# A change to a kernel

A Trainium2 kernel in raw Bass. Each change is traced through the code before it is run; then its result is given, and at the end why.

## The inputs

The reference program's inputs, by name, type and shape:

~~~text
x: float32 [64, 32, 512]
cond_128: float32 [64, 128]
fside_S_0: float32 [32]
L0_cond_W0: float32 [128, 128]
L0_cond_b0: float32 [128]
L0_cond_W1: float32 [128, 128]
L0_cond_b1: float32 [128]
L0_cond_W2: float32 [128, 8]
L0_cond_b2: float32 [8]
L0_cond_weight: float32 [8, 32, 32, 1]
L0_cond_bias_k: float32 [8, 32]
L0_attn_in_proj_w: float32 [10304, 512]
L0_attn_conv_weight: float32 [6144, 4]
L0_attn_conv_bias: float32 [6144]
L0_attn_dt_bias: float32 [64]
L0_attn_A_log: float32 [64]
L0_attn_D: float32 [64]
L0_attn_norm_weight: float32 [4096]
L0_attn_out_proj_w: float32 [512, 4096]
L0_cond2_weight: float32 [32, 8, 9]
L0_cond2_c_weight: float32 [32, 128]
L0_ffn_weight: float32 [512, 512]
L0_ffn_bias: float32 [512]
L0_ffn_centroids: float32 [64, 512]
L0_ffn_assignments: int32 [512]
~~~

## The kernel

This version passes the check below. Parts that the changes do not touch are left out, as marked.

~~~python
from contextlib import ExitStack
import concourse.bass as bass
from concourse import mybir
from concourse.alu_op_type import AluOpType as ALU
F32 = mybir.dt.float32
FR = mybir.dt.float32r
I32 = mybir.dt.int32
ACT = mybir.ActivationFunctionType
AX = mybir.AxisListType
NT = 16
NS = 32
XP = 520
# ... lines 13 to 19 stand in the diff
        self.items, self.book = [], book
    def wait(self, kind, key):
        self.items.append(("wait", kind, key))
    def op(self, fn, kind=None, key=None, step=1):
        if kind is not None:
            events = self.book.setdefault(kind, {})
            assert key not in events, (kind, key)
            events[key] = (len(events) + 1) * step
        self.items.append(("op", fn, kind, step))
    def emit(self, eng, sems):
        seen = {}
        for it in self.items:
            if it[0] == "wait":
                v = self.book[it[1]][it[2]]
                if seen.get(it[1], 0) < v:
                    eng.wait_ge(sems[it[1]], v)
                    seen[it[1]] = v
            else:
# ... lines 38 to 45 stand in the diff
            return ctx.enter_context(nc.sbuf_tensor(name, shape, dt))
        acc = sb("acc", [128, NT, XP])
        xh = sb("xh", [128, 4, 1024], FR)
        xl = sb("xl", [128, 4, 1024], FR)
        wh = sb("wh", [128, 10, 512], FR)
        wl = sb("wl", [128, 10, 512], FR)
        oh = sb("oh", [128, 4, 512], FR)
        ol = sb("ol", [128, 4, 512], FR)
        yh = sb("yh", [128, 2, 512], FR)
        yl = sb("yl", [128, 2, 512], FR)
        uf = sb("uf", [128, 128], FR)
        avh = yh[:, :, :].rearrange("p b t -> p (b t)")
        avl = yl[:, :, :].rearrange("p b t -> p (b t)")
        ah = sb("ah", [128, 8, 64], FR)
# ... lines 60 to 63 left out
        rw = sb("rw", [128, RW, 512])
        ro = sb("ro", [128, RO, 512])
        pb = sb("pb", [128, 2, 512])
        cb = sb("cb", [128, 2, 512])
        big = sb("big", [128, 9216])
        xs = big[:, 0:2048].rearrange("p (j t) -> p j t", j=4)
        gate = big[:, 2048:4096].rearrange("p (j t) -> p j t", j=4)
        xsd = big[:, 4096:6144].rearrange("p (j t) -> p j t", j=4)
# ... lines 72 to 74 left out
        dtx = sb("dtx", [128, 2, 512])
        Lt = sb("Lt", [128, 1024])
        gmt = sb("gmt", [128, 2, 128])
        y = sb("y", [128, 2, 512])
        yq = sb("yq", [128, 512])
        yg = sb("yg", [128, 512])
# ... lines 81 to 84 left out
        mh = sb("mh", [128, 2])
        C = sb("C", [128, C_END])
        P = sb("P", [128, P_END])
        AW = sb("AW", [128, NT, 32])
        agb = sb("agb", [64, 32])
        bd = sb("bd", [128, 128])
# ... lines 91 to 99 stand in the diff
        PS = ctx.enter_context(nc.psum_tensor("PS", [128, 8, 512], F32))
        PP, PT, PG, PY, PO = (0, 1), 2, 3, (4, 5), (6, 7)
        book = {}
        pe, act, dve, pool, sp = (Queue(book) for _ in range(5))
        ident = C[:, C_ID:C_ID + 128]
        f = lambda a: a.bitcast(F32)
        def bc(a, *shape):
            return a.to_broadcast(list(shape))
        sp.op(lambda e: e.dma_start(gin_t, gin), "ld_g", 0, 16)
        sp.op(lambda e: e.dma_start(C[:, :], cst), "ld_c", 0, 16)
        sp.op(lambda e: e.dma_start(P[:, :], prm), "ld_p", 0, 16)
        wb = pb[:, 0, 0:256].rearrange("p (o k) -> p o k", o=32)
        b2t, bkt = sm[:, 0:8], pb[0:8, 1, 0:32]
        sp.op(lambda e: e.dma_start(b2t, b2), "ld_b2", 0, 16)
# ... lines 114 to 119 stand in the diff
        def load_w(u, m):
            q = 10 * u + m
            if q >= RW:
                qq = q - RW
                sp.wait("w_lo", (qq // 10, qq % 10))
                sp.wait("w_hi", (qq // 10, qq % 10))
            sp.op(lambda e: e.dma_start(rw[:, q % RW, :], w_in[(10 * (u % 8) + m)]), f"ld_w{q % RW}", (u, m), 16)
        def load_o(u, j):
            q = 4 * u + j
            if q >= RO:
                qq = q - RO
# ... lines 131 to 145 stand in the diff
            if u >= 1:
                act.wait("proj", (2 * u - 1, m))
            act.op(lambda e: e.copy(wh[:, m, :], rw[:, q % RW, :]), "w_hi", (u, m))
        def split_w_lo(u, m):
            q = 10 * u + m
            pool.wait("w_hi", (u, m))
            pool.op(lambda e: e.tensor_tensor(wl[:, m, :], rw[:, q % RW, :], f(wh[:, m, :]), ALU.subtract), "w_lo", (u, m))
        def split_o_hi(u, j):
            q, c = 4 * u + j, P_NW + 4 * (u % 8) + j
            act.wait(f"ld_o{q % RO}", (u, j))
            if u >= 1:
                act.wait("O", (2 * u - 1, 3))
            act.op(lambda e: e.mul(oh[:, j, :], ro[:, q % RO, :], P[:, c:c + 1]), "o_hi", (u, j))
# ... lines 159 to 172 left out
        W0, W1, eT, W2 = gin_t[:, 0:128], gin_t[:, 128:256], gin_t[:, 256:320], gin_t[:, 320:328]
# ... lines 174 to 188 left out
        dve.op(lambda e: e.tensor_tensor(lg, PS[0:64, PT, 0:8], b2t, ALU.add), "sx", 0)
        dve.wait("sx", 0)
        dve.op(lambda e: e.tensor_reduce(nm1, lg, AX.X, ALU.max, negate=True), "sx", 1)
        act.wait("sx", 1)
# ... lines 193 to 195 left out
        dve.wait("sx", 2)
        dve.op(lambda e: e.tensor_scalar(att, eb, rc1, None, ALU.mult), "sx", 3)
        dve.wait("sx", 3)
# ... lines 199 to 202 left out
        pe.wait("sx", 4)
# ... lines 204 to 209 left out
        dve.op(lambda e: e.tensor_copy(big[:, 4096:4224], PS[:, PY[0], 0:128]), "mx", 0)
        dve.wait("mix", 1)
        dve.op(lambda e: e.tensor_copy(attT, PS[0:8, PY[1], 0:64]), "mx", 1)
        pe.wait("mx", 1)
        pe.op(lambda e: e.matmul(PS[0:64, PG, 64:96], attT, bkt, start=True, stop=True), "mix", 2)
        dve.wait("mix", 2)
        dve.op(lambda e: e.tensor_copy(agb[:, :], PS[0:64, PG, 64:96]), "mx", 2)
        dve.wait("ld_wb", 0)
        dve.wait("mx", 0)
        for c in range(4):
            tmp = big[:, 1024 * c:1024 * c + 1024].rearrange("p (t o k) -> p t o k", t=4, o=32)
            dve.op(lambda e, c=c, tmp=tmp: e.tensor_tensor(
                tmp, bc(attr[:, 4 * c:4 * c + 4, :].rearrange("p t (o k) -> p t o k", o=1), 128, 4, 32, 8),
# ... lines 223 to 228 stand in the diff
        act.op(lambda e: e.activation(s4[64:128, 1:2], s4[64:128, 0:1], ACT.Exp), "rate", 0)
        dve.wait("rate", 0)
        dve.wait("sc", 3)
        dve.op(lambda e: e.tensor_scalar(scol[64:128, 0:1], s4[64:128, 1:2], -1.0, None, ALU.mult), "al", 1)
        act.wait("ld_wd", 0)
        act.op(lambda e: e.copy(wdh[:, :], cb[:, 0, :]), "wd", 0)
        dve.wait("wd", 0)
        dve.op(lambda e: e.tensor_tensor(wdl[:, :], cb[:, 0, :], f(wdh[:, :]), ALU.subtract), "wdl", 0)
        def X_dve(T):
            if T >= 1:
                dve.wait("X", T - 1)
            dve.wait("aw", T // 4)
            dve.op(lambda e: e.tensor_tensor(
                bd[:, :].rearrange("p (b o) -> p b o", b=4), bc(AW[:, T:T + 1, :], 128, 4, 32),
                bc(C[:, C_B4:C_B4 + 4].rearrange("p (b o) -> p b o", o=1), 128, 4, 32), ALU.mult), "bd", T)
            dve.wait("mx", 2)
            dve.op(lambda e: e.tensor_tensor(
                ab[:, :].rearrange("p (b o) -> p b o", b=4), bc(agb[:, :].rearrange("p (u o) -> p u o", u=1), 64, 4, 32),
                bc(C[0:64, C_ID + 4 * T:C_ID + 4 * T + 4].rearrange("p (b o) -> p b o", o=1), 64, 4, 32), ALU.mult), "ab", T)
        def X_pe(T, free):
# ... lines 249 to 253 left out
            for k in range(4):
                pe.op(lambda e, k=k: e.matmul(PS[:, PT, 128 * k:128 * k + 128], acc[:, T, 4 + 128 * k:132 + 128 * k],
                                              bd[:, :], start=True, stop=False))
                fn = lambda e, k=k: e.matmul(PS[:, PT, 128 * k:128 * k + 128], C[0:64, C_ONE:C_ONE + 128], ab[:, :],
                                             start=False, stop=True)
                pe.op(fn, "X", T) if k == 3 else pe.op(fn)
        def X_split(T, dst_h=None):
            a = 128 * (T % 8)
            src = PS[:, PT, :].rearrange("p (k t) -> p k t", k=4)
            act.wait("X", T)
            act.op(lambda e: e.copy(xh[:, :, a:a + 128], src), "xh", T)
            dve.wait("xh", T)
            dve.op(lambda e: e.tensor_tensor(xl[:, :, a:a + 128], src, f(xh[:, :, a:a + 128]), ALU.subtract), "xl", T)
        def D_pe(b):
# ... lines 268 to 270 left out
            pe.wait("xl", 4 * b + 3)
            n = 0
            for k in range(4):
                for w, v in ((wdh, xh), (wdh, xl), (wdl, xh)):
                    fn = lambda e, k=k, w=w, v=v, n=n: e.matmul(PS[:, PT, :], w[:, 128 * k:128 * k + 128], v[:, k, a:a + 512],
                                                                start=(n == 0), stop=(n == 11))
                    pe.op(fn, "D", b) if n == 11 else pe.op(fn)
                    n += 1
        v0, v1, v2, v3 = y[:, 0, :], y[:, 1, :], yq[:, :], yg[:, :]
        def D_chain(b, n=None):
            st = [0]
            def step(fn):
                dve.op(fn, "dch", (b, st[0]))
# ... lines 284 to 289 stand in the diff
                act.wait("yl", (n - 1, 3))
                act.wait("ys1", (n - 1, 3))
            act.op(lambda e: e.activation(v0, PS[:, PT, :], ACT.Identity, bias=P[:, P_DTB:P_DTB + 1]), "dv", b)
            dve.wait("dv", b)
            step(lambda e: e.scalar_tensor_tensor(out=v1, in0=v0, scalar=-1.0, in1=v0, op0=ALU.mult, op1=ALU.min))
# ... lines 295 to 297 left out
            step(lambda e: e.tensor_scalar(v1, v2, 2.0, None, ALU.add))
            step(lambda e: e.reciprocal(v3, v1))
            step(lambda e: e.tensor_tensor(v1, v2, v3, ALU.mult))
            step(lambda e: e.tensor_tensor(v2, v1, v1, ALU.mult))
# ... lines 302 to 309 left out
        def DT_pe(b, free):
            pe.wait("dsp", b)
            pe.wait("dv", b)
            for w in free:
                pe.wait(*w)
            for i in range(4):
                fn = lambda e, i=i: e.transpose(PS[:, PO[0], 128 * i:128 * i + 128], v1[:, 128 * i:128 * i + 128], ident)
                pe.op(fn, "DT", b) if i == 3 else pe.op(fn)
        def DT_split(b):
            a = 4 * (b % 2)
            src = PS[:, PO[0], :].rearrange("p (i c) -> p i c", i=4)
            act.wait("DT", b)
            act.op(lambda e: e.copy(dtt[:, a:a + 4, :], src[:, :, 0:64]), "dtt", b)
            act.op(lambda e: e.copy(ah[:, a:a + 4, :], src[:, :, 64:128]), "ah", b)
            dve.wait("ah", b)
            dve.op(lambda e: e.tensor_tensor(al[:, a:a + 4, :], src[:, :, 64:128], f(ah[:, a:a + 4, :]), ALU.subtract), "alo", b)
# ... lines 326 to 328 left out
        def proj(n, m):
# ... lines 330 to 332 left out
            pe.wait("w_lo", (u, m))
            pe.wait("xl", 4 * (2 * half + tb) + 3)
            if q >= 2:
                pe.wait("ev", divmod(q - 2, 10))
            bank = PP[q % 2]
            i = 0
            for k in range(4):
                for w, v in ((wh, xh), (wh, xl), (wl, xh)):
                    fn = lambda e, k=k, w=w, v=v, i=i: e.matmul(PS[:, bank, :], w[:, m, 128 * k:128 * k + 128],
# ... lines 342 to 344 left out
        def evac(n, m):
            half, g, tb = who(n)
            q = 10 * n + m
            bank = PP[q % 2]
            act.wait("proj", (n, m))
            if m < 6:
                z = 6 * n + m
                if z >= 2:
                    act.wait("tap", (*divmod(z - 2, 6), 2))
                    act.wait("silu", divmod(z - 2, 6))
                c = 6 * g + m
                if z == 0:
                    act.wait("mx", 1)
# ... lines 358 to 364 left out
            else:
                if n >= 1:
                    act.wait("yg", (n - 1, 3))
                act.op(lambda e: e.activation(gate[:, m - 6, :], PS[:, bank, :], ACT.Silu), "ev", (n, m))
        def taps(n, m):
            half, g, tb = who(n)
            z, c = 6 * n + m, 6 * g + m
            cv = cb[:, z % 2, :].rearrange("p (s t) -> p s t", t=32)
# ... lines 373 to 381 left out
        def silu(n, m):
            z = 6 * n + m
            act.wait("tap", (n, m, 2))
            if m < 2:
                if n >= 1:
                    act.wait("G", (n - 1, 3))
                dst = (Bs, Cs)[m]
            else:
                if n >= 1:
                    act.wait("T", (n - 1, 3))
                    act.wait("xsd", (n - 1, 3))
                dst = xs[:, m - 2, :]
            act.op(lambda e: e.activation(dst, cb[:, z % 2, :], ACT.Silu), "silu", (n, m))
        def xsd_op(n, j):
            half, g, tb = who(n)
            act.wait("silu", (n, 2 + j))
# ... lines 398 to 401 left out
        def av(n):
# ... lines 403 to 405 left out
            pool.wait("ah", b)
            pool.wait("alo", b)
# ... lines 408 to 414 left out
        def seg(n):
# ... lines 416 to 418 left out
            if n == 0:
                pe.wait("alo", 0)
            for r in range(2):
                if n >= 1:
                    pe.wait("acc", (n - 1, 2 + r))
# ... lines 424 to 426 left out
        def expo(n):
            for r in range(2):
                act.wait("seg", (n, r))
                if n >= 1:
                    act.wait("M", (n - 1, 3))
                act.op(lambda e, r=r: e.activation(Lt[:, 512 * r:512 * r + 512], PS[:, PO[r], :], ACT.Exp), "L", (n, r))
        def A(n, i):
            z, a = 4 * n + i, 128 * i
            if i == 0 and n in block_at:
                pe.wait("dv", block_at[n])
            for m in range(6):
                pe.wait("silu", (n, m))
            if z >= 1:
                pe.wait("dtx", divmod(z - 1, 4))
            if z == 0:
                pe.wait("alo", 0)
            for j in range(4):
                fn = lambda e, j=j: e.transpose(PS[:, PT, 128 * j:128 * j + 128], xs[:, j, a:a + 128], ident)
                pe.op(fn, "T", (n, i)) if j == 3 else pe.op(fn)
            pe.wait(*shared[0])
            shared[0] = ("Gm", (n, i))
            pe.op(lambda e: e.matmul(PS[:, PG, 128 * (i % 2):128 * (i % 2) + 128], Bs[:, a:a + 128], Cs[:, a:a + 128],
                                     start=True, stop=True), "G", (n, i))
        def A_dve(n, i):
            half, g, tb = who(n)
            z, r = 4 * n + i, i % 2
            dve.wait("T", (n, i))
            dve.wait("dtt", 2 * half + tb)
            if z >= 2:
                dve.wait("Y", divmod(z - 2, 4))
            dve.op(lambda e: e.tensor_tensor(
                dtx[:, r, :].rearrange("p (h c) -> p h c", h=8), PS[:, PT, :].rearrange("p (h c) -> p h c", h=8),
                bc(dtt[:, 4 * tb + i, 8 * g:8 * g + 8].rearrange("p (h o) -> p h o", o=1), 128, 8, 64), ALU.mult), "dtx", (n, i))
            dve.wait("G", (n, i))
            if z >= 2:
                dve.wait("M", divmod(z - 2, 4))
            dve.op(lambda e: e.tensor_tensor(gmt[:, r, :], PS[:, PG, 128 * r:128 * r + 128], C[:, C_GM:C_GM + 128], ALU.mult),
                   "Gm", (n, i))
        def M_dve(n, i):
            r = i % 2
            if i >= 2 or n >= 1:
                dve.wait("Y", divmod(4 * n + i - 2, 4))
            dve.wait("L", (n, i // 2))
            dve.wait("Gm", (n, i))
            dve.op(lambda e: e.tensor_tensor(
                Mb[:, r], bc(Lt[:, 256 * i:256 * i + 256].rearrange("p (h o t) -> p h o t", h=8, o=1), 128, 8, 4, 32),
                bc(gmt[:, r, :].rearrange("p (o q t) -> p o q t", o=1, q=4), 128, 8, 4, 32), ALU.mult), "M", (n, i))
        def Y(n, i):
            z, r = 4 * n + i, i % 2
            pe.wait("M", (n, i))
            pe.wait("dtx", (n, i))
            if z >= 2:
                pe.wait("y", divmod(z - 2, 4))
            for h in range(8):
                c = 64 * (h % 2)
                fn = lambda e, h=h, c=c: e.matmul(PS[c:c + 64, PY[r], 128 * (h // 2):128 * (h // 2) + 128],
                                                  dtx[:, r, 64 * h:64 * h + 64], Mb[:, r, h], start=True, stop=True)
                pe.op(fn, "Y", (n, i)) if h == 7 else pe.op(fn)
        def y_dve(n, i):
            z, r, a = 4 * n + i, i % 2, 128 * i
            dve.wait("Y", (n, i))
            for j in range(4):
                dve.wait("xsd", (n, j))
# ... lines 490 to 493 left out
            if z >= 2:
                dve.wait("yq", divmod(z - 2, 4))
                dve.wait("yg", divmod(z - 2, 4))
# ... lines 497 to 507 left out
        def y_act(n, i):
# ... lines 509 to 515 left out
            act.wait("yg", (n, i))
# ... lines 517 to 520 left out
        def y_pool(n, i):
            z, r = 4 * n + i, i % 2
            pool.wait("yq", (n, i))
# ... lines 524 to 530 left out
            pool.wait("yh", (n, i))
# ... lines 532 to 546 left out
        def rstd_pool(n, i):
# ... lines 548 to 550 left out
            if z >= 4:
                pool.wait("acc", divmod(z - 4, 4))
            pool.op(lambda e: e.tensor_tensor(rs[:, i:i + 1], vr[:, i:i + 1], mh[:, 0:1], ALU.pow), "rs", (n, i))
        def O(n, i):
            z, r, u = 4 * n + i, i % 2, n // 2
            pe.wait("yh", (n, i))
# ... lines 557 to 560 left out
            if i == 0 and n in block_at:
                pe.wait("ah", block_at[n])
                pe.wait("alo", block_at[n])
            if z >= 2:
                pe.wait("acc", divmod(z - 2, 4))
            q = 0
            for j in range(4):
                for v, w in ((yh, oh), (yh, ol), (yl, oh)):
                    fn = lambda e, j=j, v=v, w=w, q=q: e.matmul(PS[:, PO[r], :], v[:, r, 128 * j:128 * j + 128], w[:, j, :],
                                                                start=(q == 0), stop=(q == 11))
                    pe.op(fn, "O", (n, i)) if q == 11 else pe.op(fn)
                    q += 1
        def add_out(n, i):
            half, g, tb = who(n)
            T, r = 8 * half + 4 * tb + i, i % 2
            dve.wait("O", (n, i))
            dve.wait("rs", (n, i))
            dve.wait("X", T)
            if n >= 2 and g >= 1:
# ... lines 580 to 604 stand in the diff
            real, prev = n < NS, n >= 1
# ... lines 606 to 622 stand in the diff
                        rstd_dve(n - 1, m - 2)
# ... lines 624 to 636 stand in the diff
                    if m < 6:
                        taps(n, m)
                    if 1 <= m <= 6:
                        silu(n, m - 1)
                    if m == 6:
                        xsd_op(n, 0)
# ... lines 643 to 654 stand in the diff
                    if m == 5:
                        D_pe(b)
                        D_chain(b, n)
                if prev:
                    if m <= 2:
                        Y(n - 1, m + 1)
# ... lines 661 to 663 left out
                if real:
# ... lines 665 to 667 left out
                    if m >= 7:
                        A(n, m - 7)
                    if m == 9:
                        Y(n, 0)
                        if b is not None:
                            DT_pe(b, [("L", (n, 0))])
# ... lines 674 to 791 stand in the diff
            r = T % 2
            banks = (PY, PO)[r]
            lgt = PS[:, banks[1], 224:288]
            nm, sx, rc = s4[:, 2 + r:3 + r], s4[:, 4 + r:5 + r], s4[:, 6 + r:7 + r]
            d = spots[T]
            dve.wait("ff", T)
            if T >= 1:
                dve.wait("fn", T - 1)
                dve.wait("q", T - 1)
            dve.op(lambda e: e.tensor_reduce(s4[:, 0:1], lgt, AX.X, ALU.max), "fm", T)
            dve.wait("fm", T)
            dve.op(lambda e: e.tensor_scalar(nm, s4[:, 0:1], -10.0, None, ALU.mult), "fn", T)
            act.wait("fn", T)
            if T >= 2:
                act.wait("pm", T - 2)
                act.wait("qm", T - 2)
# ... lines 808 to 822 stand in the diff
            dve.wait("pp", T)
            dve.wait("pm", T - 1)
            dve.op(lambda e: e.tensor_tensor(pmx[:, :], pmx[:, :], ex[:, r, :], ALU.max), "pm", T)
# ... lines 826 to 840 stand in the diff
        dve.op(lambda e: e.tensor_reduce(sm[:, 40:41], PS[0:64, PT, 0:128], AX.X, ALU.max), "cs", 0)
        dve.wait("cs", 0)
        dve.op(lambda e: e.tensor_scalar(csel, bc(sm[:, 40:41], 64, 128), 0.01, None, ALU.is_gt), "cs", 1)
        pe.wait("cs", 1)
# ... lines 845 to 870 stand in the diff
        block.sync(lambda e: sp.emit(e, sems))
        block.tensor(lambda e: pe.emit(e, sems))
        block.scalar(lambda e: act.emit(e, sems))
        block.vector(lambda e: dve.emit(e, sems))
        block.gpsimd(lambda e: pool.emit(e, sems))
def kernel(x, cond_128, fside_S_0, L0_cond_W0, L0_cond_b0, L0_cond_W1, L0_cond_b1, L0_cond_W2, L0_cond_b2,
           L0_cond_weight, L0_cond_bias_k, L0_attn_in_proj_w, L0_attn_conv_weight, L0_attn_conv_bias, L0_attn_dt_bias,
           L0_attn_A_log, L0_attn_D, L0_attn_norm_weight, L0_attn_out_proj_w, L0_cond2_weight, L0_cond2_c_weight,
           L0_ffn_weight, L0_ffn_bias, L0_ffn_centroids, L0_ffn_assignments):
    import numpy as np
    import concourse.bacc as bacc
    from concourse.bass_utils import run_bass_kernel_spmd
    A = np.asarray
    cat = np.concatenate
    xa = A(x).reshape(16, 128, 512)
    embT = A(cond_128).T
    gin = cat([A(L0_cond_W0), A(L0_cond_W1), embT, A(L0_cond_W2)], axis=1)
    b2 = np.tile(A(L0_cond_b2)[None, :], (64, 1))
    wbank = np.tile(A(L0_cond_weight)[..., 0].transpose(2, 1, 0).reshape(32, 256), (4, 1))
# ... lines 890 to 895 left out
    w_in = np.stack([lay(slice(r, r + 128)) for r in rows])
    w_dt = lay(np.concatenate([np.arange(10240, 10304)] * 2))
    w_out = A(L0_attn_out_proj_w).T.reshape(32, 128, 512)
    cw, cb = A(L0_attn_conv_weight), A(L0_attn_conv_bias)
    cc = []
    for g in range(8):
        cc += [4096 + 128 * g, 5120 + 128 * g] + [512 * g + 128 * j for j in range(4)]
    cwp = np.stack([cw[c:c + 128] for c in cc], axis=1).reshape(128, 192)
    cbp = np.stack([cb[c:c + 128] for c in cc], axis=1)
    Dp = np.repeat(A(L0_attn_D), 64).reshape(32, 128).T
# ... lines 906 to 912 stand in the diff
    same = seq[:, None] == seq[None, :]
    cst = np.zeros((128, C_END), np.float32)
# ... lines 915 to 921 stand in the diff
    cst[:, C_V:C_V + 32] = s[:, None] <= np.arange(32)[None, :]
    cst[:, C_B4:C_B4 + 4] = seq[:, None] == np.arange(4)[None, :]
# ... lines 924 to 937 stand in the diff
        a = np.ascontiguousarray(a)
# ... lines 939 to 944 stand in the diff
~~~

## The check

Each version is built for the chip and then run in the instruction-level simulator with its race detector on. The run must end, and the outputs must be finite and agree with the reference within bounds. A version can fail by a data race, a semaphore race, a deadlock, NaN or inf, wrong values, a read of memory that it has not written, or a refusal by the build. The simulator fills memory that was never written with NaN and refuses most reads of bytes that still belong to an earlier tile.

## Change 1, to the kernel above

~~~diff
--- before.py
+++ after.py
@@ -13,7 +13,7 @@
 RW = 3
 RO = 2
 C_ID, C_U, C_GM, C_WM, C_ONE, C_R, C_V, C_B4, C_T16, C_IOTA, C_END = 0, 128, 256, 384, 512, 640, 768, 800, 804, 820, 821
-P_CW, P_CB, P_D, P_NW, P_B0, P_B1, P_DTB, P_AL, P_END = 0, 192, 240, 272, 304, 305, 306, 307, 308
+P_CW, P_CB, P_D, P_NW, P_B0, P_B1, P_DTB, P_AL, P_FS, P_END = 0, 192, 240, 272, 304, 305, 306, 307, 308, 309
 GELU_IN = 128 + 128 + 64 + 8
 class Queue:
     def __init__(self, book, step=1):
@@ -38,8 +38,8 @@
                 ins = it[1](eng)
                 if it[2] is not None:
                     ins.then_inc(sems[it[2]], it[3])
-def adaln_attn_ffn_kernel(nc, x, emb, gin, b2, wbank, biask, w_in, w_dt, w_out, prm, cst, cw2, ctxw, cbias,
-                          w_ffn, b_ffn, asg, out):
+def adaln_attn_ffn_kernel(nc, x, emb, gin, b2, wbank, biask, w_in, w_dt, w_out, prm, cst, cw4, ctxw,
+                          w_ffn, b_ffn, asg, x2s, out):
     ctx = ExitStack()
     with ctx:
         def sb(name, shape, dt=F32):
@@ -91,9 +91,9 @@
         ab = sb("ab", [64, 128])
         sm = sb("sm", [64, 64])
         scol = sb("scol", [128, 2])
-        bB = ro[:, :, :].rearrange("p b t -> p (b t)")[:, 0:576]
-        gin_t = y[:, :, :].rearrange("p b t -> p (b t)")[:, 0:GELU_IN]
-        w2c = rw[:, :, :].rearrange("p b t -> p (b t)")[:, 0:1152].rearrange("p (k c) -> p k c", k=9)
+        gin_t = y[:, 0, 0:GELU_IN]
+        w4 = sb("w4", [128, 3, 32])
+        cxb = sb("cxb", [128, NT])
         s4 = sb("s4", [128, 8])
         pmx = sb("pmx", [128, 64])
         ex = sb("ex", [128, 2, 64])
@@ -114,6 +114,8 @@
         sp.op(lambda e: e.dma_start(pb[:, 0, 0:256], wbank), "ld_wb", 0, 16)
         sp.op(lambda e: e.dma_start(bkt, biask), "ld_bk", 0, 16)
         sp.op(lambda e: e.dma_start(cb[:, 0, :], w_dt), "ld_wd", 0, 16)
+        sp.op(lambda e: e.dma_start(y[:, 1, 0:96], cw4), "ld_c4", 0, 16)
+        sp.op(lambda e: e.dma_start(yq[:, 0:128], ctxw), "ld_cx", 0, 16)
         for c in range(4):
             sp.op(lambda e, c=c: e.dma_start(acc[:, 4 * c:4 * c + 4, 4:516], x[4 * c:4 * c + 4].rearrange("t p d -> p t d")),
                   f"ld_x{c}", 0, 16)
@@ -131,15 +133,6 @@
                 sp.wait("o_lo", (qq // 4, qq % 4))
                 sp.wait("o_hi", (qq // 4, qq % 4))
             sp.op(lambda e: e.dma_start(ro[:, q % RO, :], w_out[4 * (u % 8) + j]), f"ld_o{q % RO}", (u, j), 16)
-        for u in range(16):
-            if u == 0:
-                for m in range(10):
-                    load_w(0, m)
-            for j in range(4):
-                load_o(u, j)
-            if u < 15:
-                for m in range(10):
-                    load_w(u + 1, m)
         def split_w_hi(u, m):
             q = 10 * u + m
             act.wait(f"ld_w{q % RW}", (u, m))
@@ -223,6 +216,21 @@
                 bc(wb.rearrange("p (u o) k -> p u o k", u=1), 128, 4, 32, 8), ALU.mult), "mxa", c)
             dve.wait("mxa", c)
             dve.op(lambda e, c=c, tmp=tmp: e.tensor_reduce(AW[:, 4 * c:4 * c + 4, :], tmp, AX.X, ALU.add), "aw", c)
+        dve.wait("ld_c4", 0)
+        dve.op(lambda e: e.tensor_tensor(w4[:, :, :].rearrange("p q o -> p (q o)"), y[:, 1, 0:96], C[:, C_WM:C_WM + 96],
+                                         ALU.mult), "w4", 0)
+        pe.wait("ld_cx", 0)
+        pe.wait("mx", 0)
+        pe.op(lambda e: e.matmul(PS[:, PY[0], 128:192], yq[:, 0:128], eT, start=True, stop=True), "cx", 0)
+        cxt = yq[:, 128:192].rearrange("p (t b) -> p t b", b=4)
+        dve.wait("cx", 0)
+        dve.op(lambda e: e.tensor_tensor(cxt, PS[:, PY[0], 128:192].rearrange("p (t b) -> p t b", b=4),
+                                         bc(C[:, C_B4:C_B4 + 4].rearrange("p (o b) -> p o b", o=1), 128, 16, 4), ALU.mult),
+               "cxm", 0)
+        dve.wait("cxm", 0)
+        dve.op(lambda e: e.tensor_reduce(yq[:, 192:208], cxt, AX.X, ALU.add), "cxm", 1)
+        dve.wait("cxm", 1)
+        dve.op(lambda e: e.tensor_scalar(cxb[:, :], yq[:, 192:208], P[:, P_FS:P_FS + 1], None, ALU.add), "cxm", 2)
         dve.wait("ld_p", 0)
         dve.op(lambda e: e.tensor_scalar(s4[64:128, 0:1], P[64:128, P_AL:P_AL + 1], 80.0, None, ALU.min), "al", 0)
         act.wait("al", 0)
@@ -284,6 +292,10 @@
                 dve.wait("dch", (b, st[0]))
                 st[0] += 1
             act.wait("D", b)
+            if b == 0:
+                act.wait("cx", 0)
+                act.wait("cxm", 2)
+                act.wait("w4", 0)
             if b >= 1:
                 act.wait("DT", b - 1)
             if n is not None and n >= 1:
@@ -580,25 +592,20 @@
                 dve.wait("acc", (n - 2, i))
             dve.op(lambda e: e.scalar_tensor_tensor(out=acc[:, T, 4:516], in0=PS[:, PO[r], :], scalar=rs[:, i:i + 1],
                                                     in1=acc[:, T, 4:516], op0=ALU.mult, op1=ALU.add), "acc", (n, i))
-        for m in range(10):
-            split_w_hi(0, m)
-            split_w_lo(0, m)
         for T in range(4):
             X_dve(T)
             X_pe(T, [("mix", 2), ("xl", T - 1)] if T else [("sx", 0)])
             X_split(T)
         D_pe(0)
         D_chain(0)
-        DT_pe(0, [])
-        DT_split(0)
+        for m in range(10):
+            split_w_hi(0, m)
+            split_w_lo(0, m)
         block_at = {0: 1, 15: 2, 16: 3}
         def X_tile(T, n):
-            free = [("xl", T - 1)]
-            if n == 0:
-                free += [("alo", 0), ("ah", 0)]
-            else:
+            free = [("xl", T - 1), ("dv", (T - 1) // 4)] if T % 4 == 0 else [("xl", T - 1)]
+            if n >= 1:
                 free.append(("dtx", (n - 1, 3)))
-            X_dve(T)
             X_pe(T, free)
             X_split(T)
         def stage(n):
@@ -606,17 +613,11 @@
             b = block_at.get(n)
             for m in range(10 if real else 6):
                 if prev:
+                    if m <= 1:
+                        A_dve(n - 1, m + 2)
+                        M_dve(n - 1, m + 2)
                     if m <= 3:
                         y_dve(n - 1, m)
-                    if m == 0:
-                        A_dve(n - 1, 2)
-                        M_dve(n - 1, 1)
-                    if m == 1:
-                        A_dve(n - 1, 3)
-                        M_dve(n - 1, 2)
-                    if m == 2:
-                        M_dve(n - 1, 3)
-                    if m <= 3:
                         y_act(n - 1, m)
                         y_pool(n - 1, m)
                     if 2 <= m <= 5:
@@ -624,13 +625,16 @@
                         rstd_pool(n - 1, m - 2)
                         add_out(n - 1, m - 2)
                 if real:
-                    if m == 5:
+                    if m == (6 if n == 0 else 5):
                         av(n)
                     if m == 8:
                         A_dve(n, 0)
                     if m == 9:
                         A_dve(n, 1)
                         M_dve(n, 0)
+                        M_dve(n, 1)
+                if b is not None and 2 <= m <= 5:
+                    X_dve(4 * b + m - 2)
                 if real:
                     proj(n, m)
                     evac(n, m)
@@ -643,12 +647,16 @@
                         xsd_op(n, 1)
                     if m in (7, 8):
                         xsd_op(n, m - 5)
+                    if n % 2 == 0 and 5 <= m <= 8:
+                        split_o_hi(n // 2, m - 5)
                     if n % 2 == 0 and m >= 6:
-                        split_o_hi(n // 2, m - 6)
                         split_o_lo(n // 2, m - 6)
                     if n % 2 == 1 and n < NS - 1:
                         split_w_hi(n // 2 + 1, m)
                         split_w_lo(n // 2 + 1, m)
+                if n == 0 and m == 1:
+                    DT_pe(0, [])
+                    DT_split(0)
                 if b is not None:
                     if 2 <= m <= 5:
                         X_tile(4 * b + m - 2, n)
@@ -674,118 +682,139 @@
                             DT_split(b)
                 if prev and m == 0:
                     A(n - 1, 3)
-        for n in range(NS + 1):
-            stage(n)
+                if n == NS:
+                    if m == 0:
+                        one_hot()
+                    if m <= 3:
+                        weights2(m)
+                    second(m)
         end_n = NS - 1
-        cwr = big[:, 4608:5760]
-        sp.wait("y", (end_n, 3))
-        sp.wait("yg", (end_n, 3))
-        sp.wait("Y", (end_n, 3))
-        sp.op(lambda e: e.dma_start(cwr, cw2), "ld_cw", 0, 16)
-        fin = big[:, 0:96]
-        sp.op(lambda e: e.dma_start(fin, ctxw), "ld_cx", 0, 16)
-        cbt = big[0:64, 96:128]
-        sp.op(lambda e: e.dma_start(cbt, cbias), "ld_cb", 0, 16)
+        def last_acc(T):
+            return ("acc", (16 * (T // 8) + 14 + (T // 4) % 2, T % 4))
+        def store_x2(T):
+            sp.wait(*last_acc(T))
+            sp.wait("pad", 1)
+            sp.op(lambda e: e.dma_start(x2s[T], acc[:, T, :]), f"sx{T // 4}", T, 16)
+        def G_of(T):
+            w = (wh, wl)[(T % 4) // 2][:, :, :].rearrange("p a b -> p (a b)").bitcast(F32)
+            return w[:, 2068 * (T % 2):2068 * (T % 2) + 2068].rearrange("p (b c) -> p b c", b=4)
+        def load_G(T):
+            sp.wait(f"sx{T // 4}", 4 * (T // 4) + 3)
+            if T < 4:
+                sp.wait("proj", (end_n, 4 if T % 2 == 0 else 8))
+            else:
+                sp.wait("cv", T - 4)
+            for j in range(4):
+                src = bass.AP(x2s.tensor, T * 128 * XP + j, [[XP, 32], [32 * XP, 4], [1, 517]])
+                sp.op(lambda e, j=j, src=src: e.dma_start(G_of(T)[32 * j:32 * j + 32], src), f"ld_G{T % 4}", (T, j), 16)
+        xhf = xh[:, :, :].rearrange("p a b -> p (a b)")
+        xlf = xl[:, :, :].rearrange("p a b -> p (a b)")
+        fh = xhf[:, 0:2304].rearrange("p (k c) -> p k c", k=4)
+        fl = xlf[:, 0:2304].rearrange("p (k c) -> p k c", k=4)
+        rwf = rw[:, :, :].rearrange("p a b -> p (a b)")
+        rof = ro[:, :, :].rearrange("p a b -> p (a b)")
+        raws = (rwf[:, 0:576], rwf[:, 576:1152], rof[:, 0:576], rwf[:, 0:576])
+        bB = pb[:, :, :].rearrange("p a b -> p (a b)")[:, 0:576]
+        asi, asf, ohf = xs[0:64, 2, :].bitcast(I32), xs[0:64, 3, :], Lt[0:64, 0:512]
+        def x3_slot(f32r, T):
+            return f32r[:, 2304 + 512 * (T % 3):2816 + 512 * (T % 3)]
+        for u in range(16):
+            if u == 0:
+                for m in range(10):
+                    load_w(0, m)
+            for j in range(4):
+                load_o(u, j)
+            if u < 15:
+                for m in range(10):
+                    load_w(u + 1, m)
+            if u == 8:
+                for T in range(8):
+                    store_x2(T)
+        sp.wait("w_lo", (15, 9))
+        for k in (0, 1):
+            sp.op(lambda e, k=k: e.dma_start(raws[k], w_ffn[k]), f"ld_f{k}", 0, 16)
         sp.wait("o_lo", (15, 3))
+        sp.op(lambda e: e.dma_start(raws[2], w_ffn[2]), "ld_f2", 0, 16)
+        load_G(0)
+        load_G(2)
+        load_G(1)
+        load_G(3)
+        sp.wait("fl", 0)
+        sp.op(lambda e: e.dma_start(raws[3], w_ffn[3]), "ld_f3", 0, 16)
+        sp.wait("silu", (end_n, 5))
         sp.op(lambda e: e.dma_start(bB, b_ffn), "ld_bf", 0, 16)
-        asi = big[0:64, 512:1024].bitcast(I32)
+        sp.wait("T", (end_n, 3))
+        for j in range(4):
+            sp.wait("xsd", (end_n, j))
         sp.op(lambda e: e.dma_start(asi, asg), "ld_as", 0, 16)
-        raw = big[:, 5888:8192].rearrange("p (k c) -> p k c", k=4)
-        sp.op(lambda e: e.dma_start(raw, w_ffn), "ld_wf", 0, 16)
-        act.wait("ld_wf", 0)
-        act.wait("proj", (end_n, 9))
-        fh = wh[:, 0:5, :].rearrange("p a b -> p (a b)")[:, 0:2304].rearrange("p (k c) -> p k c", k=4)
-        fl = wl[:, 0:5, :].rearrange("p a b -> p (a b)")[:, 0:2304].rearrange("p (k c) -> p k c", k=4)
-        act.op(lambda e: e.copy(fh, raw), "fh", 0)
-        pool.wait("fh", 0)
-        pool.op(lambda e: e.tensor_tensor(fl, raw, f(fh), ALU.subtract), "fl", 0)
-        dve.wait("ld_cw", 0)
-        dve.wait("w_lo", (15, 9))
-        dve.op(lambda e: e.tensor_tensor(w2c, cwr.rearrange("p (k c) -> p k c", k=9),
-                                         bc(C[:, C_WM:C_WM + 128].rearrange("p (o c) -> p o c", o=1), 128, 9, 128),
-                                         ALU.mult), "w2c", 0)
-        pe.wait("ld_cx", 0)
-        pe.wait("alo", 3)
-        pe.wait("dtx", (end_n, 3))
-        pe.op(lambda e: e.matmul(PS[0:64, PT, 0:32], fin[:, 32:96], fin[:, 0:32], start=True, stop=True), "cx", 0)
-        dve.wait("cx", 0)
-        dve.wait("ld_cb", 0)
-        cx = sm[:, 0:32]
-        dve.op(lambda e: e.tensor_tensor(cx, PS[0:64, PT, 0:32], cbt, ALU.add), "cxs", 0)
-        cxr = (pb[:, 0, :], pb[:, 1, :], cb[:, 0, :], cb[:, 1, :])
-        bdx = big[0:64, 2048:4096]
-        dve.wait("cxs", 0)
-        dve.op(lambda e: e.tensor_tensor(
-            bdx.rearrange("p (b o) -> p b o", b=64), bc(cx.rearrange("p (u o) -> p u o", u=1), 64, 64, 32),
-            bc(C[0:64, C_ID:C_ID + 64].rearrange("p (b o) -> p b o", o=1), 64, 64, 32), ALU.mult), "bdx", 0)
-        pe.wait("bdx", 0)
-        for c in range(4):
-            if c >= 1:
-                pe.wait("cxr", c - 1)
-            pe.op(lambda e, c=c: e.matmul(PS[:, PT, :], C[0:64, C_ONE:C_ONE + 128], bdx[:, 512 * c:512 * c + 512],
-                                          start=True, stop=True), "cr", c)
-            act.wait("cr", c)
-            act.op(lambda e, c=c: e.copy(cxr[c], PS[:, PT, :]), "cxr", c)
-        ohf = Lt[0:64, 0:512]
-        asf = Lt[0:64, 512:1024]
-        dve.wait("ld_as", 0)
-        dve.op(lambda e: e.tensor_copy(asf, asi), "oh0", 0)
-        dve.wait("oh0", 0)
-        dve.op(lambda e: e.tensor_scalar(ohf, asf, C[0:64, C_IOTA:C_IOTA + 1], None, ALU.is_equal), "oh1", 0)
-        dve.op(lambda e: e.memset(pmx[:, :], 0.0), "pm", -1)
-        spots = [big[:, 512 * T:512 * T + 512] for T in range(NT)]
+        for T in range(8, 12):
+            store_x2(T)
+        def weights2(k):
+            act.wait(f"ld_f{k}", 0)
+            act.wait("proj", (end_n, 9))
+            act.op(lambda e: e.copy(fh[:, k, :], raws[k]), "fh", k)
+            pool.wait("fh", k)
+            pool.op(lambda e: e.tensor_tensor(fl[:, k, :], raws[k], f(fh[:, k, :]), ALU.subtract), "fl", k)
+        def one_hot():
+            dve.wait("ld_as", 0)
+            dve.op(lambda e: e.tensor_copy(asf, asi), "oh0", 0)
+            dve.wait("oh0", 0)
+            dve.wait("M", (end_n, 3))
+            dve.op(lambda e: e.tensor_scalar(ohf, asf, C[0:64, C_IOTA:C_IOTA + 1], None, ALU.is_equal), "oh1", 0)
+            dve.op(lambda e: e.memset(pmx[:, :], 0.0), "pm", -1)
+        spots = [big[:, 2048 + 512 * T:2560 + 512 * T] for T in range(14)] + [dtx[:, 0, :], dtx[:, 1, :]]
         qs = sb("qs", [128, NT])
-        x3 = y
         def conv2(T):
-            a, bank = 128 * (T % 8), PP[T % 2]
-            pe.wait("w2c", 0)
-            pe.wait("acc", (NS - 2 if (T // 4) % 2 == 0 else NS - 1, T % 4) if T >= 8 else (14 + (T // 4) % 2, T % 4))
-            pe.wait("pad", 1)
+            bank = PP[T % 2]
+            pe.wait(f"ld_G{T % 4}", (T, 3))
             if T >= 2:
                 pe.wait("x3", T - 2)
             else:
                 pe.wait("ev", (end_n, 8 + T))
+            G = G_of(T)
+            for q, off in enumerate((0, 4, 5)):
+                for b in range(4):
+                    fn = lambda e, q=q, b=b, off=off: e.matmul(PS[32 * b:32 * b + 32, bank, :], w4[:, q, :],
+                                                               G[:, b, off:off + 512], start=(q == 0), stop=(q == 2))
+                    pe.op(fn, "cv", T) if (q == 2 and b == 3) else pe.op(fn)
+        def x3_act(T):
+            act.wait("cv", T)
+            if T >= 2:
+                act.wait("xt", T - 2)
+            else:
+                act.wait("T", (end_n, 3))
+            act.op(lambda e: e.activation(xs[:, T % 2, :], PS[:, PP[T % 2], :], ACT.Identity, bias=cxb[:, T:T + 1]), "x3", T)
+        def turn(T):
+            pe.wait("x3", T)
+            if T >= 1:
+                pe.wait("x3l", T - 1)
+            else:
+                pe.wait("dtx", (end_n, 3))
             for k in range(4):
-                for d in range(9):
-                    fn = lambda e, k=k, d=d: e.matmul(PS[:, bank, 128 * k:128 * k + 128],
-                                                      acc[:, T, 128 * k + d:128 * k + d + 128], w2c[:, d, :],
-                                                      start=(d == 0), stop=(d == 8))
-                    pe.op(fn, "cv", T) if (k == 3 and d == 8) else pe.op(fn)
-        def x3_ops(T):
-            a, bank, r = 128 * (T % 8), PP[T % 2], T % 2
-            src = PS[:, bank, :].rearrange("p (k t) -> p k t", k=4)
-            x3v = x3[:, r, :].rearrange("p (k t) -> p k t", k=4)
-            dve.wait("cv", T)
-            dve.wait("cxr", 3)
-            if T < 2:
-                dve.wait("yq", (end_n, 3))
-            if T >= 2:
-                dve.wait("x3l", T - 2)
-            dve.op(lambda e: e.tensor_tensor(x3v, src, bc(cxr[T // 4][:, 128 * (T % 4):128 * (T % 4) + 128].rearrange("p (o t) -> p o t", o=1),
-                                                          128, 4, 128), ALU.add), "x3", T)
-            act.wait("x3", T)
-            if T >= 8:
-                act.wait("ff", T - 8)
-            act.op(lambda e: e.copy(xh[:, :, a:a + 128], x3v), "x3h", T)
-            pool.wait("x3h", T)
-            pool.op(lambda e: e.tensor_tensor(xl[:, :, a:a + 128], x3v, f(xh[:, :, a:a + 128]), ALU.subtract), "x3l", T)
+                fn = lambda e, k=k: e.transpose(PS[:, PT, 128 * k:128 * k + 128], xs[:, T % 2, 128 * k:128 * k + 128], ident)
+                pe.op(fn, "xt", T) if k == 3 else pe.op(fn)
+        def x3_split(T):
+            act.wait("xt", T)
+            if T >= 3:
+                act.wait("ff", T - 3)
+            act.op(lambda e: e.copy(x3_slot(xhf, T), PS[:, PT, :]), "x3h", T)
+            dve.wait("x3h", T)
+            dve.op(lambda e: e.tensor_tensor(x3_slot(xlf, T), PS[:, PT, :], f(x3_slot(xhf, T)), ALU.subtract), "x3l", T)
         def ffn(T):
-            a, r = 128 * (T % 8), T % 2
-            banks = (PY, PO)[r]
+            banks = (PY, PO)[T % 2]
             pe.wait("x3l", T)
-            pe.wait("fl", 0)
+            pe.wait("fl", 3)
             if T >= 2:
                 pe.wait("dn", (T - 2, 1))
-                pe.wait("se", T - 2)
             else:
                 pe.wait("y" if T == 0 else "acc", (end_n, 3))
             for c in range(2):
                 q = 0
                 for k in range(4):
-                    for v, w in ((xh, fh), (xh, fl), (xl, fh)):
-                        fn = lambda e, k=k, v=v, w=w, q=q, c=c: e.matmul(PS[:, banks[c], 0:288], v[:, k, a:a + 128],
-                                                                         w[:, k, 288 * c:288 * c + 288],
-                                                                         start=(q == 0), stop=(q == 11))
+                    for v, w in ((xhf, fh), (xhf, fl), (xlf, fh)):
+                        fn = lambda e, k=k, v=v, w=w, q=q, c=c: e.matmul(
+                            PS[:, banks[c], 0:288], x3_slot(v, T)[:, 128 * k:128 * k + 128],
+                            w[:, k, 288 * c:288 * c + 288], start=(q == 0), stop=(q == 11))
                         pe.op(fn, "ff", T) if (q == 11 and c == 1) else pe.op(fn)
                         q += 1
         def ffn_ops(T):
@@ -808,15 +837,11 @@
             act.op(lambda e: e.activation(ex[:, r, :], lgt, ACT.Exp, bias=nm, scale=10.0, accum_out=sx), "se", T)
             dve.wait("ld_bf", 0)
             if T == 0:
-                dve.wait("fl", 0)
-                dve.wait("cr", 3)
-                dve.wait("w2c", 0)
-                dve.wait("oh0", 0)
+                dve.wait("yh", (end_n, 3))
                 dve.wait("Y", (end_n, 3))
             dve.op(lambda e: e.tensor_tensor(d[:, 0:288], PS[:, banks[0], 0:288], bB[:, 0:288], ALU.add), "dn", (T, 0))
             dve.wait("se", T)
             dve.op(lambda e: e.tensor_tensor(d[:, 288:512], PS[:, banks[1], 0:224], bB[:, 288:512], ALU.add), "dn", (T, 1))
-            dve.wait("se", T)
             dve.op(lambda e: e.reciprocal(rc, sx), "frc", T)
             dve.wait("frc", T)
             dve.op(lambda e: e.tensor_scalar(ex[:, r, :], ex[:, r, :], rc, None, ALU.mult), "pp", T)
@@ -826,15 +851,30 @@
             dve.op(lambda e: e.tensor_reduce(s4[:, 1:2], ex[:, r, :], AX.X, ALU.max), "qm", T)
             dve.wait("qm", T)
             dve.op(lambda e: e.tensor_scalar(qs[:, T:T + 1], s4[:, 1:2], 0.01, None, ALU.is_gt), "q", T)
-        for T in range(NT + 1):
-            if T < NT:
-                conv2(T)
-                x3_ops(T)
-            if T >= 1:
-                ffn(T - 1)
-                ffn_ops(T - 1)
+            dve.wait("q", T)
+            dve.op(lambda e: e.scalar_tensor_tensor(out=d, in0=d, scalar=qs[:, T:T + 1], in1=acc[:, T, 4:516],
+                                                    op0=ALU.mult, op1=ALU.add), "res", T)
+        def second(step):
+            if step < NT:
+                conv2(step)
+                x3_act(step)
+            if 1 <= step <= NT:
+                turn(step - 1)
+                x3_split(step - 1)
+            if 2 <= step <= NT + 1:
+                ffn(step - 2)
+                ffn_ops(step - 2)
+            if step == 6:
+                for T in range(12, 16):
+                    store_x2(T)
+            if step + 4 < NT:
+                load_G(step + 4)
+        for n in range(NS + 1):
+            stage(n)
+        for step in range(6, NT + 2):
+            second(step)
         pe.wait("pm", NT - 1)
-        pe.wait("cxr", 3)
+        pe.wait("x3l", NT - 1)
         pe.op(lambda e: e.transpose(PS[0:64, PT, 0:128], pmx[:, :], ident), "pt", 0)
         dve.wait("pt", 0)
         csel = gmt[0:64, 0, 0:128]
@@ -845,26 +885,13 @@
         pe.wait("oh1", 0)
         pe.wait("var", (end_n, 3))
         pe.op(lambda e: e.matmul(PS[:, PG, :], csel, ohf, start=True, stop=True), "rsel", 0)
-        rowm = yg[:, :]
         dve.wait("rsel", 0)
-        dve.op(lambda e: e.tensor_copy(rowm, PS[:, PG, :]), "rm", 0)
-        dve.wait("rm", 0)
-        pool.wait("rm", 0)
-        pool.wait("dn", (NT - 1, 1))
         for T in range(NT):
-            d = spots[T]
-            eng, k = (pool, "mp") if T % 3 == 2 else (dve, "md")
-            if eng is dve:
-                dve.wait("dn", (T, 1))
-            eng.op(lambda e, d=d: e.tensor_tensor(d, d, rowm, ALU.mult), k, T)
-        for T in range(NT):
-            d = spots[T]
-            dve.wait("mp" if T % 3 == 2 else "md", T)
-            dve.wait("q", T)
-            dve.op(lambda e, d=d, T=T: e.scalar_tensor_tensor(out=d, in0=d, scalar=qs[:, T:T + 1], in1=acc[:, T, 4:516],
-                                                              op0=ALU.mult, op1=ALU.add), "res", T)
-            sp.wait("res", T)
-            sp.op(lambda e, d=d, T=T: e.dma_start(out[T], d), "st", T, 16)
+            dve.wait("res", T)
+            dve.wait(f"sx{T // 4}", 4 * (T // 4) + 3)
+            dve.op(lambda e, T=T: e.copy_predicated(acc[:, T, 4:516], PS[:, PG, :].bitcast(I32), spots[T]), "fin", T)
+            sp.wait("fin", T)
+            sp.op(lambda e, T=T: e.dma_start(out[T], acc[:, T, 4:516]), "st", T, 16)
         sp.wait("st", NT - 1)
         sems = {k: ctx.enter_context(nc.semaphore("s_" + k)) for k in book}
         block = ctx.enter_context(nc.Block())
@@ -906,7 +933,7 @@
     nw = A(L0_attn_norm_weight).reshape(32, 128).T
     dtb = np.tile(A(L0_attn_dt_bias), 2)[:, None]
     alog = np.tile(A(L0_attn_A_log), 2)[:, None]
-    prm = cat([cwp, cbp, Dp, nw, A(L0_cond_b0)[:, None], A(L0_cond_b1)[:, None], dtb, alog], axis=1)
+    prm = cat([cwp, cbp, Dp, nw, A(L0_cond_b0)[:, None], A(L0_cond_b1)[:, None], dtb, alog, np.tile(A(fside_S_0), 4)[:, None]], axis=1)
     p = np.arange(128)
     s = p % 32
     seq = p // 32
@@ -915,7 +942,8 @@
     cst[:, C_ID:C_ID + 128] = np.eye(128)
     cst[:, C_U:C_U + 128] = same & (p[:, None] > p[None, :])
     cst[:, C_GM:C_GM + 128] = same & (p[None, :] >= p[:, None])
-    cst[:, C_WM:C_WM + 128] = (p[:, None] // 8) == (p[None, :] // 8)
+    m4 = (s[:, None] // 8) == (np.arange(32)[None, :] // 8)
+    cst[:, C_WM:C_WM + 96] = cat([m4, m4, m4 & (seq[:, None] == 3)], axis=1)
     cst[:, C_ONE:C_ONE + 128] = 1.0
     b = np.arange(64)
     cst[:64, C_R:C_R + 128] = (b[:, None] % 4) == seq[None, :]
@@ -924,14 +952,14 @@
     cst[:64, C_T16:C_T16 + 16] = (b[:, None] // 4) == np.arange(16)[None, :]
     cst[:, C_IOTA] = p
     w2 = A(L0_cond2_weight)
-    cw2 = np.tile(np.tile(w2.transpose(1, 2, 0), (4, 1, 1)), (4, 1, 4)).reshape(128, 9 * 128)
-    ctxw = cat([A(L0_cond2_c_weight).T, embT], axis=1)
-    cbias = np.tile(A(fside_S_0)[None, :], (64, 1))
-    w_ffn = cat([A(L0_ffn_weight).T, A(L0_ffn_centroids).T], axis=1).reshape(4, 128, 576).transpose(1, 0, 2)
+    wt = np.tile(w2.transpose(1, 2, 0), (4, 1, 1))
+    cw4 = np.concatenate([np.stack([wt[:, j], wt[:, 4 + j], wt[:, 8]], axis=1) for j in range(4)]).reshape(128, 96)
+    ctxw = np.tile(A(L0_cond2_c_weight).T, (1, 4))
+    w_ffn = cat([A(L0_ffn_weight).T, A(L0_ffn_centroids).T], axis=1).reshape(4, 128, 576)
     b_ffn = np.tile(cat([A(L0_ffn_bias), np.zeros(64, np.float32)])[None, :], (128, 1))
     asg = np.tile(A(L0_ffn_assignments)[None, :], (64, 1))
     arrays = dict(x=xa, emb=embT, gin=gin, b2=b2, wbank=wbank, biask=A(L0_cond_bias_k), w_in=w_in, w_dt=w_dt, w_out=w_out,
-                  prm=prm, cst=cst, cw2=cw2, ctxw=ctxw, cbias=cbias, w_ffn=w_ffn, b_ffn=b_ffn, asg=asg)
+                  prm=prm, cst=cst, cw4=cw4, ctxw=ctxw, w_ffn=w_ffn, b_ffn=b_ffn, asg=asg)
     nc = bacc.Bacc("TRN2", target_bir_lowering=False, num_devices=1, dynamic_dma_scratch_size=1024)
     maps, args = {}, []
     for name, a in arrays.items():
@@ -939,6 +967,7 @@
         maps[f"in_{name}"] = a
         args.append(nc.dram_tensor(f"in_{name}", a.shape, mybir.dt.from_np(a.dtype), kind="ExternalInput").ap())
     o = nc.dram_tensor("out_x", (16, 128, 512), F32, kind="ExternalOutput").ap()
-    adaln_attn_ffn_kernel(nc, *args, o)
+    x2s = nc.dram_tensor("x2s", (16, 128, XP), F32, kind="Internal").ap()
+    adaln_attn_ffn_kernel(nc, *args, x2s, o)
     r = run_bass_kernel_spmd(nc, [maps], core_ids=[0])
     return r.results[0]["out_x"].reshape(64, 32, 512)
~~~

### Trace

1. Hunks in diff order.
 - Constants: `P_FS` = 308, `P_END` = 309.
 - Signature: `cw4` and `x2s` in, `cw2` and `cbias` out.
 - Buffers: `gin_t` is now written `y[:, 0, 0:GELU_IN]`; `w4` (384 B) and `cxb` (64 B) are new.
 - SP queue: loads `ld_c4` into `y[:, 1, 0:96]` and `ld_cx` into `yq[:, 0:128]`; the weight-load loop moves later in the text.
 - Prologue: `w4`, `cx`, `cxm` on DVE and PE, bank `PY[0]` columns 128:192; three act waits in `D_chain`.
 - Stage order: `split_w_*`, `DT_pe(0)`, `X_dve`, `A_dve`/`M_dve`, `av` and `split_o_hi` move.
 - Tail: `second`, `one_hot`, `weights2`, `store_x2` and `load_G` run from stage `NS`; `sx0..3`, `ld_G0..3`, `ld_f0..3` are new semaphores; `fin` uses `copy_predicated`.
 - Host: new constants, `x2s` in DRAM.

2. Parameters: 192+48+32+32+1+1+1+1+1 = 309 columns, matching `P_END`. `np.tile(A(fside_S_0), 4)` gives 128 rows from 32. This fits.

3. Conv layout: `src` is `[[XP,32],[32*XP,4],[1,517]]` at offset `j`, so `G[32j+s, b, c]` = x2[32b+s, c+j]; the last column is 3+516 = 519, inside XP = 520. With offsets 0, 4, 5 the taps are 0–3, 4–7 and, through `m4 & (seq == 3)`, tap 8 alone. The last read is 5+512 = 517. The groups interleave four `b` in one bank, with `start` on each `b`. Does one start wipe another? The Trainium skill's PSUM page confines the clear to the quadrants written, and each `b` writes its own 32 partitions, so it does not.

4. Prologue reuse: `D_chain(0)` writes `v0 = y[:, 0]`, where `eT` lies. `act.wait("cx", 0)`, `("cxm", 2)` and `("w4", 0)` precede that write; the DVE writes to `v1` and `v2` come after `dve.wait("dv", b)`. Bank `PY[0]` is protected by `pe.wait("mx", 0)`. One oddity: `cxm` 2 reads `P[:, P_FS:P_FS + 1]` above `dve.wait("ld_p", 0)`. Whether the load is already ordered depends on the gelu lines (174-188), which are left out; nothing is concluded from it.

5. SP order at `u == 8`: `load_w(9, 9)` has q = 99, so it waits `w_lo` for 96, that is (9, 6), made in stage 17. `store_x2(0..7)` then waits at most `acc (15, 3)`, made in stage 16 at m = 5. That is earlier, so SP moves on.

6. G slots: `G_of(0)` covers wh columns 0:2068, m 0..4, freed by `proj (31, 4)`. `G_of(1)` covers 2068:4136, m 4..8, freed by `proj (31, 8)`. Stage 31 makes no split, since `n < NS - 1` fails. Four DMAs share each `ld_G`, but the wait is on key (T, 3), the full 64 of that trip, and the next trip starts only after `cv`. This use is ordered.

7. SP tail up to `ld_as`: after the four `load_G`, it waits `fl 0`, then `silu (31, 5)`, `T (31, 3)`, `xsd (31, 0..3)`. `fl 0` comes from `weights2(0)` at stage 32, m = 0; `T (31, 3)` comes from `A(n - 1, 3)` at the same m. Does `ld_as` depend on DVE work behind `one_hot`? `A(31, 3)` needs `dtx (31, 2)` and `Gm (31, 2)`, both from `A_dve(31, 2)`, queued on DVE at m = 0 before `one_hot`. So `ld_as` itself can arrive.

8. Stage order of M. Stage 31, m = 9 queues `M_dve(n, 0)` and `M_dve(n, 1)`: M (31, 0) and (31, 1). Stage 32 has `if m <= 1:` with `A_dve(n - 1, m + 2)` and `M_dve(n - 1, m + 2)`: m = 0 gives M (31, 2), m = 1 gives M (31, 3). For a middle stage the same moves hold: M (15, 3) is queued at stage 16, m = 1, and its `Y (15, 1)` is queued on PE at stage 16, m = 0, so ordinary stages run.

9. `one_hot` at stage 32. The call sits in the m loop: `if n == NS: if m == 0: one_hot()`, the last thing at m = 0. Its DVE items are `dve.wait("ld_as", 0)`, the cast, `dve.wait("oh0", 0)`, then `dve.wait("M", (end_n, 3))`, then the compare into `ohf = Lt[0:64, 0:512]`, then the memset of `pmx`. The wait is meant to protect `Lt`, which M reads. Which queue raises M? `M_dve` ends in `dve.op(... "M", (n, i))`, the same DVE queue.

10. Values: M has 4 × 32 = 128 keys, step 1, and (31, 3) is the last, value 128. When DVE reaches this wait, it has issued M up to (31, 2), value 127. The 128th increment belongs to `M_dve(31, 3)`, appended at m = 1, behind the wait.

11. Could the wait vanish? `emit` skips a wait only if `seen.get(it[1], 0) < v` is false, and that map keeps earlier waits of this queue. No earlier DVE wait can have asked for 128: the `M` waits in `A_dve` name `divmod(z - 2, 4)`, at most (31, 1) for z = 127, and even that is queued later, at m = 1. So `eng.wait_ge(sems["M"], 128)` is emitted. `book` is complete by then, so the lookup finds the key and nothing is reported while tracing.

12. Could another engine supply the increment? `M` is a kind used only in `M_dve`. The Trainium skill's PSUM page calls the VectorE queue strict FIFO, so the later M cannot pass the wait. DVE stops at 127 of 128. PE then stops at `Y (31, 3)` on `M (31, 3)`, and `acc (31, 3)`, the remaining stores and the outputs never come.

13. Remaining places, briefly. `raws[3]` reuses `rw` after `sp.wait("fl", 0)`. `bB` in `pb` follows `silu (31, 5)`, which itself waits `tap (31, 5, 2)`; the tap bodies are left out. X at T = 4 gets `("dv", 0)` for bank `PT`, and `D_chain(1)` waits `DT 0`, now issued at stage 0, m = 1, ahead of m = 5. `copy_predicated` takes a PSUM mask as I32 with two SBUF tensors. That is one PSUM input, within the stated limit. Space grows by about 448 B per partition for new buffers.

14. Weighing: the self-wait in `one_hot` holds on every schedule, since producer and waiter share one in-order queue with the waiter first. No certain earlier fault was found in the printed lines. The forecast is a hang in the last stage, DVE stuck on `M` at 127 and the other engines behind it.

Verdict before the run: it deadlocks (chance of passing: 3 in 100).

### Result

The version deadlocked.

~~~text
DeadlockException: Deadlock detected!
simulate(): machine quiescent with 11 timeline(s) still parked — deadlock:
  Core 0: DVE waits for an instruction of its own.
  Core 0: DVE is stuck at I-18903 (TensorScalarPtr, kernel.py:763): s_M (Sem181) is 127 and must be >= 128. DVE I-18911 (TensorTensor, kernel.py:483) would add 1, but comes 5 instructions after this wait, on the same engine.
  Core 0: PE is stuck at I-10535 (Matmult, kernel.py:550): s_Gm (Sem180) is 127 and must be >= 128. DVE I-18909 (TensorTensor, kernel.py:475) would add 1, but comes 4 instructions after I-18903, where DVE is stuck.
  Core 0: SP is stuck at I-793 (DMACopy, kernel.py:709): s_cv (Sem200) is 1 and must be >= 2. PE I-10549 (Matmult, kernel.py:777) would add 1, but comes 13 instructions after I-10535, where PE is stuck; 14 more instructions would add to it.
  Core 0: ACT is stuck at I-14358 (EventSemaphore, just before kernel.py:527): s_y (Sem183) is 125 and must be >= 126. DVE I-18914 (TensorTensor, kernel.py:509) would add 1, but comes 7 instructions after I-18903, where DVE is stuck; 2 more instructions would add to it.
  Core 0: PL is stuck at I-21132 (EventSemaphore, just before kernel.py:538): s_yq (Sem185) is 125 and must be >= 126. ACT I-14359 (Activation, kernel.py:527) would add 1, but comes 1 instruction after I-14358, where ACT is stuck; 2 more instructions would add to 
~~~

## Trying a fix

Steps 9 to 12 found it: I-18903 needs s_M 128, and I-18911 follows on DVE. Same slip: `ffn(0)` needs `y (31, 3)` and `ffn(1)` needs `acc (31, 3)`, queued on DVE behind `ffn_ops`. So `one_hot` moves to m = 1 and `second` two steps later.

~~~diff
--- before.py
+++ after.py
@@ -684,9 +684,10 @@
                     A(n - 1, 3)
                 if n == NS:
-                    if m == 0:
+                    if m == 1:
                         one_hot()
                     if m <= 3:
                         weights2(m)
-                    second(m)
+                    if m >= 2:
+                        second(m - 2)
         end_n = NS - 1
         def last_acc(T):
@@ -872,5 +873,5 @@
         for n in range(NS + 1):
             stage(n)
-        for step in range(6, NT + 2):
+        for step in range(4, NT + 2):
             second(step)
         pe.wait("pm", NT - 1)
~~~

At m = 1, M (31, 3) precedes the wait in `one_hot`. `ffn(0)` falls at m = 4, after `y_dve(31, 3)`; `ffn(1)` at m = 5, after `add_out(31, 3)`. The last loop starts at step 4, so every step still runs once, in order, and four steps overlap stage 32. No buffer or semaphore is added. The risk is the left-out PE lines of stage 32, or a race in the tail, which has hardly run yet. Chance of passing: 77 in 100.

The patched version passed the check.

The pass confirms that the hang is gone; the patched version was not run on a chip. The patch cures the fault and keeps the wait on `M`. No run moved `one_hot` alone, so the second cycle rests on the code. Steps 4 and 5 of `second` lose their place in stage 32. By the printed code, `one_hot` could also stand at a later m, up to m = 4 ahead of `second(2)`.

## Why change 1 failed

The deciding rule is that an engine cannot pass its own blocked wait. The Trainium skill's PSUM page gives VectorE strict FIFO, so a chip would hang too (not run). The same holds for a cycle through PE: `ffn_ops` must not wait on DVE ahead of the work that `ffn` needs. The kernel before the change made the one-hot and the FFN after all stages, and the one-hot had no such wait.

The trace in hindsight. Steps 8 to 11 decided it.

Step 1 is false in that `store_x2` and `load_G` "run from stage `NS`": SP queues `store_x2(0..7)` at `u == 8`, and step 5 itself places their last wait in stage 16; `load_G(0)` waits only for stage 31's `proj (31, 4)` and the stores.

Step 9 is false in "the last thing at m = 0": `weights2(m)` and `second(m)` follow, though they add nothing to DVE at that m.

Step 12 is false in "PE then stops at `Y (31, 3)` on `M (31, 3)`": PE is stuck earlier, at I-10535, on `s_Gm`.

The trace missed that `second(2)` at m = 2 queues `ffn_ops(0)` on DVE ahead of `y_dve(31, 3)`, which `ffn(0)` needs.

Step 7's `Gm (31, 2)` rests partly on left-out lines, which may alter `shared[0]`. Step 4's `ld_p` doubt concerns lines that the patch leaves as they were, and the patched version passes.

To carry over. When a step is moved earlier or given a new wait, compare each wait it carries with its own engine's queue: if the increment that meets the wait is appended later on that engine, it hangs. Follow waits through other engines back to that queue too.
